# A change to a kernel

A Trainium2 kernel in raw Bass. Each change is traced through the code before it is run; then its result is given, and at the end why.

## The inputs

The reference program's inputs, by name, type and shape:

~~~text
x: float32 [6250, 128]
src: int32 [200000]
dst: int32 [200000]
edge_attr_16: float32 [200000, 16]
edge_weight: float32 [200000]
L0_gnn_w_q: float32 [128, 128]
L0_gnn_w_k: float32 [128, 128]
L0_gnn_w_v: float32 [128, 128]
L0_gnn_w_o: float32 [128, 128]
L0_gnn_b_o: float32 [128]
L1_gnn_W_rel: float32 [128, 128]
L1_gnn_b_rel: float32 [128]
L1_gnn_W_root: float32 [128, 128]
L2_gnn_W_self: float32 [2, 128, 128]
L2_gnn_b_self: float32 [2, 128]
L2_gnn_W_neigh: float32 [2, 128, 128]
L2_gnn_b_neigh: float32 [2, 128]
L2_gnn_layer_bias: float32 [2, 128]
L2_gnn_W_agg: float32 [128, 128]
L2_gnn_b_agg: float32 [128]
L3_gnn_W: float32 [4, 128, 32]
L3_gnn_a_l: float32 [4, 32, 1]
L3_gnn_a_r: float32 [4, 32, 1]
L3_gnn_bias: float32 [128]
~~~

## The kernel

This version passes the check below. Parts that the changes do not touch are left out, as marked.

~~~python
from contextlib import ExitStack
import concourse.bass as bass
from concourse import mybir
P = 128
N = 6250
E = 200000
D = 128
EDGE_ATTRS = 16
TILES = -(-E // P)
BLOCKS = -(-N // P)
GROUP = 7
GROUPS = BLOCKS // GROUP
TCOLS = -(-TILES // P)
AGG_W = 132
HEADS0, DH0 = 8, 16
HEADS3, DH3 = 4, 32
SCALE0 = DH0 ** -0.5
EPS = 1e-5
SLOPE = 0.2
ROW3 = HEADS3 * (DH3 + 2)
BIG = 1e38
PAIRS = BLOCKS * P // 2
BPAIRS = P // 2
HI2 = 2 * BLOCKS
SEG = HI2 + 2
NSEG = 3
ROUND = 16
BATCH = 8
CHUNK = P
BSTEPS = -(-(TILES + PAIRS) // ROUND) * ROUND
BROUNDS = BSTEPS // ROUND
BCHUNKS = -(-BSTEPS // CHUNK)
BCOLS = BCHUNKS * CHUNK
PER_LOOP = 2
LOOPS = (BCHUNKS - 1) // PER_LOOP
assert LOOPS * PER_LOOP == BCHUNKS - 1
BANK = 512
BANKS = 4
SLOTS = PAIRS + 2 * ROUND
FIELDS = 5
F_LO, F_Q, F_W, F_SIG, F_DST = range(FIELDS)
COUNTED, WEIGHTED, SIGMOID = range(NSEG)
KINDS = 4
R_CUR, R_NEXT, R_PREV, R_PLACE = range(KINDS)
WIN = 64
WSLOTS = WIN * P
WEDGES = WSLOTS - 1
WINDOWS = -(-E // WEDGES)
LAST_TILES = -(-(E - (WINDOWS - 1) * WEDGES + 1) // P)
TILES3 = (WINDOWS - 1) * WIN + LAST_TILES
STEPS3 = TILES3 + BLOCKS - 1
DEPTH = 3
ROWS3 = DEPTH * WIN
HALVES = P // WIN
TCOLS3 = -(-STEPS3 // P)
ROUNDS3 = (WINDOWS - 1) // DEPTH
PADN = E + 13000
RIGHT_N = P * 1664
STEP_KINDS = 5
S_ROW, S_CUR, S_NEXT, S_PREV, S_BLOCK = range(STEP_KINDS)
TAB_KINDS = 3
T_SRC, T_CARRY, T_PLACE = range(TAB_KINDS)
SUB = 8
HOTS = 2
assert ROUNDS3 * DEPTH == WINDOWS - 1 and HALVES * WIN == P and TCOLS3 * P >= WINDOWS * WIN
assert (TCOLS3 * HALVES - 1) * WEDGES + WSLOTS + 2 <= min(PADN, RIGHT_N + 2)
PAD_DST = 20000.0
assert GROUPS * GROUP == BLOCKS and TILES <= TCOLS * P
AGG2, HEADS = range(2)
PASSES = 2
L0, L1, L2A, L2B = range(4)
LAYER_SEG = (SIGMOID, COUNTED, WEIGHTED, WEIGHTED)
LAGS = (2, 1, 1, 1)
CRING = 3
ALU = mybir.AluOpType
ACT = mybir.ActivationFunctionType
AX = mybir.AxisListType.X
# ... lines 78 to 80 left out
DVE_ONLY = (mybir.EngineType.DVE,)
SP_ONLY = (mybir.EngineType.SP,)
PE_ONLY = (mybir.EngineType.PE,)
ACT_ONLY = (mybir.EngineType.Activation,)
def build(nc, x, src, dst, edge_attr, edge_weight, w, out):
    ctx = ExitStack()
    with ctx:
        def sb(name, shape, dt=F32):
            return ctx.enter_context(nc.sbuf_tensor(name, shape, dt))
        def sem(name):
            return ctx.enter_context(nc.semaphore(name))
        def dram(name, shape, dt=F32):
            return nc.dram_tensor(name, shape, dt, kind="Internal").ap()
# ... lines 94 to 107 left out
        X = sb("X", [P, BLOCKS, D])
        field = sb("field", [P, 2 * BLOCKS * D + 20608])
        H = field[:, 0:BLOCKS * D].rearrange("p (b f) -> p b f", f=D)
# ... lines 111 to 117 left out
        iota = sb("iota", [P, P])
        pidx = sb("pidx", [P, 1])
        ident = sb("ident", [P, P])
# ... lines 121 to 124 left out
        W_NAMES = ("q", "k", "v", "o", "rel", "root", "self0", "self1", "neigh0", "neigh1", "agg", "heads", "left", "right")
        B_NAMES = ("o", "rel", "self0", "neigh0", "layer0", "self1", "neigh1", "layer1", "agg", "out")
        params = sb("params", [P, len(W_NAMES) + len(B_NAMES), D])
        w_all = params[:, 0:len(W_NAMES), :]
        W = {k: w_all[:, i, :] for i, k in enumerate(W_NAMES)}
# ... lines 130 to 147 left out
        before = sb("before", [P, 3, BLOCKS])
# ... lines 149 to 170 left out
        def carve(base):
            at = [0]
            def piece(n):
                at[0] += n
                assert at[0] <= base.shape[-1], (at[0], base.shape)
                return base[:, at[0] - n:at[0]]
            return piece
        piece = carve(arena)
        attr_stage = piece(6 * P * EDGE_ATTRS)
        TR = piece(TCOLS * FIELDS * P).rearrange("p (c k e) -> p c k e", k=FIELDS, e=P)
        piece = carve(H2flat)
        edge_i = [piece(TCOLS * P).bitcast(I32) for _ in range(3)]
        flag_rows = piece(CHUNK)[0:BCHUNKS, :]
        tile_row, pair_row = (piece(2 * CHUNK)[0:BCHUNKS, :].rearrange("p (i s) -> p i s", i=2) for _ in range(2))
        pair_row_i = piece(KINDS * CHUNK)[0:BCHUNKS, :].bitcast(I32).rearrange("p (i s) -> p i s", i=KINDS)
        piece = carve(arena)
        evac = [piece(NSEG * ROUND * SEG).rearrange("p (w c) -> p w c", w=NSEG) for _ in range(2)]
        prod = [piece(BATCH * NSEG * SEG).rearrange("p (s c) -> p s c", s=BATCH) for _ in range(2)]
        place_hot = [piece(BATCH * P).rearrange("p (s c) -> p s c", s=BATCH) for _ in range(2)]
        step_stage = [piece(FIELDS * P).rearrange("p (k e) -> p k e", k=FIELDS) for _ in range(2)]
        step_tab = [piece(FIELDS * P).rearrange("p (k s) -> p k s", k=FIELDS) for _ in range(2)]
        piece = carve(arena)
        adj_in = [piece(BPAIRS * SEG).rearrange("p (g c) -> p g c", c=SEG) for _ in range(CRING)]
        piece = carve(work[:, :, :].rearrange("p i f -> p (i f)"))
        h_stage, yT, hT, vs, vsT, lin = ([piece(D) for _ in range(CRING)] for _ in range(6))
        kv = [piece(2 * D) for _ in range(CRING)]
        norm_b = [small[:, i, 0:12] for i in range(CRING)]
        head_score = [small[:, 3 + i, 0:HEADS0] for i in range(CRING)]
        piece = carve(arena)
        HT = piece(BLOCKS * ROW3).rearrange("p (b h f) -> p b h f", h=HEADS3, f=DH3 + 2)
        piece = carve(H2flat)
# ... lines 202 to 204 left out
        piece = carve(field[:, :])
        AGGX = piece((BLOCKS + 1) * AGG_W)
        AGG = AGGX[:, AGG_W:].rearrange("p (b f) -> p b f", f=AGG_W)
# ... lines 208 to 211 left out
        piece = carve(work[:, :, :].rearrange("p i f -> p (i f)"))
# ... lines 213 to 221 left out
        win_right = place_rows[0:WIN, 0:DEPTH * HEADS3, :].rearrange("p c e -> p (c e)").rearrange("p (i e h) -> p i e h", i=DEPTH, h=HEADS3)
        win_tab = cmp[:, 0:DEPTH * TAB_KINDS * WIN].rearrange("p (i k t) -> p i k t", i=DEPTH, k=TAB_KINDS)
        win_step = bank_rows[:, :, :, :].rearrange("p a k s -> p (a k s)")[:, 0:DEPTH * STEP_KINDS * WIN]\
            .rearrange("p (i k s) -> p i k s", i=DEPTH, k=STEP_KINDS)
        win_dst = small[:, :, :].rearrange("p i f -> p (i f)")[0:WIN, 0:DEPTH * (P + 2)].bitcast(I32)\
            .rearrange("p (i e) -> p i e", i=DEPTH)
        psum = ctx.enter_context(nc.psum_tensor("psum", [P, 8 * BANK], F32))
        ps = [psum[:, i * 2 * BANK:(i + 1) * 2 * BANK] for i in range(4)]
        banks = psum[:, 0:BANKS * BANK]
        ps_tab = [psum[:, 4 * BANK:5 * BANK], psum[:, 5 * BANK:5 * BANK + P]]
        ps_y = [psum[:, i * BANK:i * BANK + 2 * D] for i in range(CRING)]
        ps_t = psum[:, 3 * BANK:3 * BANK + D]
        ps_kv = psum[:, 4 * BANK:4 * BANK + 2 * D]
        ps_q = psum[:, 5 * BANK:5 * BANK + D]
        ps_o = psum[:, 6 * BANK:6 * BANK + D]
        ps_v = psum[:, 7 * BANK:7 * BANK + D]
        loaded_x = sem("loaded_x")
        loaded_edges = sem("loaded_edges")
        loaded_attr = [sem(f"loaded_attr{i}") for i in range(5)]
# ... lines 241 to 264 left out
        bank_rows_stored = sem("bank_rows_stored")
        bank_rows_loaded = sem("bank_rows_loaded")
        step_index_ready = sem("step_index_ready")
        bases_loaded = sem("bases_loaded")
        step_rows_landed = [sem(f"step_rows_landed{i}") for i in range(2)]
        chunk_open = sem("chunk_open")
        step_rows_shifted = sem("step_rows_shifted")
        step_rows_turned = sem("step_rows_turned")
        step_tab_ready = sem("step_tab_ready")
        banks_cleared = sem("banks_cleared")
        group_hot = sem("group_hot")
        batch_ready = sem("batch_ready")
        step_added = sem("step_added")
        pair_copied = sem("pair_copied")
        pairs_stored = [sem(f"pairs_stored{i}") for i in range(2)]
        adj_loaded = [sem(f"adj_loaded{i}") for i in range(CRING)]
        h_staged = sem("h_staged")
        h_turned = sem("h_turned")
        hT_copied = sem("hT_copied")
# ... lines 284 to 369 left out
        def tiled(a, width):
            yield slice(0, P), slice(0, fullc), a[0:fullc * P * P * width].rearrange("(c p e) -> p c e", p=P, e=P * width)
            yield slice(0, rest), fullc, a[fullc * P * P * width:full_tiles * P * width].rearrange("(p e) -> p e", e=P * width)
            yield slice(rest, rest + 1), fullc, a[full_tiles * P * width:].rearrange("(p e) -> p e", p=1)
        WLOADS = len(W) + len(bias)
        attr = edge_attr.rearrange("e a -> (e a)")
        EAW = P * EDGE_ATTRS
        LOGITS = TR[:, :, F_SIG, :]
        moments0 = cmp[:, 0:BLOCKS * 2].rearrange("p (b m) -> p b m", m=2)
        root0, scale0, shift0 = (cmp[:, BLOCKS * i:BLOCKS * (i + 1)] for i in (2, 3, 4))
        ATTR = [(slice(3 * i, 3 * i + 3), (i % 2) * 3 * EAW) for i in range(4)] + [(slice(12, 13), 0)]
        def grp_of(t, g):
            return t[:, bass.ds(g * GROUP, GROUP), :]
        def one(t, b):
            return t[:, b, :] if isinstance(b, int) else t[:, bass.ds(b, 1), :].rearrange("p a f -> p (a f)")
        def col(t, b):
            return t[:, b:b + 1] if isinstance(b, int) else t[:, bass.ds(b, 1)]
        def strided(a, first, *steps):
            return bass.AP(tensor=a.tensor, offset=first, ap=[list(s) for s in steps])
        def bank3(i):
            return psum[:, i * BANK:(i + 1) * BANK]
        ps_el, ps_alpha, ps_chain, ps_seam = (bank3(4 + i) for i in range(4))
        LAYER_H = ((H, H2), (H2, H), (H, H2), (H2, H))
        NB = BLOCKS
        def over_blocks(engine, layer, body):
            more = LAGS[layer]
            for b in range(CRING):
                body(b, b, 0)
            with engine.Fori(1, NB // CRING) as k:
                for j in range(CRING):
                    body(k * CRING + j, CRING + j, k)
            for b in range(NB - NB % CRING, NB + more):
                body(b, b, b // CRING)
        def ring(layer, j, back=0):
            return (layer * NB + j - back) % CRING
        TAB_LOADS = 7
        def span_of(a, w, n):
            view = strided(a, 0, [WEDGES, TCOLS3 * HALVES], [P, WIN], [1, n])
            return view[bass.ds(w, 1), :, :].rearrange("a p e -> (a p) e")
        def right_span(w):
            view = strided(right_edges, 0, [WEDGES * HEADS3, TCOLS3 * HALVES], [P * HEADS3, WIN], [1, P * HEADS3])
            return view[bass.ds(w, 1), :, :].rearrange("a p e -> (a p) e")
# ... lines 412 to 454 left out
            def load_banks(c, slot):
                sp.dma_start(bank_rows[:, slot, :, :],
                             bank_rows_d.rearrange("(a k) s -> a k s", a=1)[:, :, bass.ds(c * CHUNK, CHUNK)])\
                    .then_inc(bank_rows_loaded, 16)
# ... lines 459 to 492 left out
                def body(b, j, u):
                    if j >= NB:
                        return
                    n = b + layer * NB
                    slot = ring(layer, j)
                    sp.wait_ge(y_summed, n + 1)
                    at = b * (BPAIRS * SEG) + SEG
                    sp.dma_start(adj_in[slot].rearrange("p g c -> p (g c)"),
                                 rows_d[:, at:at + BPAIRS * SEG] if isinstance(b, int) else rows_d[:, bass.ds(at, BPAIRS * SEG)])\
                        .then_inc(adj_loaded[slot], 16)
# ... lines 503 to 511 left out
            def load_tab(w, i):
                sp.dma_start(win_tab[:, i, :, :].rearrange("p k t -> p (k t)"),
                             tab_d[bass.ds(w, 1), :, :, :].rearrange("a p k t -> (a p) (k t)")).then_inc(tab_loaded[i], 16)
                sp.dma_start(win_step[0:1, i, :, :],
                             step_d.rearrange("(a k) s -> a k s", a=1)[:, :, bass.ds(w * WIN, WIN)]).then_inc(step_loaded[i], 16)
            def load_edges(w, i):
                sp.dma_start(win_dst[:, i, :], span_of(dst_pad, w, P + 2)).then_inc(edges_loaded[i], 16)
                sp.dma_start(win_logw[:, i, :], span_of(logw_pad, w, P)).then_inc(edges_loaded[i], 16)
            def load_right(w, i):
                sp.dma_start(win_right[:, i, :, :].rearrange("p e h -> p (e h)"),
                             right_span(w)).then_inc(right_loaded[i], 16)
# ... lines 523 to 539 left out
            def reload(k, i, ahead, inputs):
                w = k * DEPTH + i
                sp.wait_ge(row_added, w * WIN + (WIN + ADDED3))
                sp.sem_inc(window_open, 1)
                sp.wait_ge(block_copied, w * WIN + (WIN + COPIED3))
                sp.sem_inc(window_open, 1)
                load_tab(w + ahead, i)
                if inputs:
                    load_edges(w + ahead, i)
                    load_right(w + ahead, i)
# ... lines 550 to 564 left out
        def _(pool):
# ... lines 566 to 629 left out
            def store_tab(kind, t):
                pool.dma_start(tab_w[:, :, :, kind, :].rearrange("e c h t -> e (c h) t"), t.rearrange("e (w t) -> e w t", t=WIN))\
                    .then_inc(tab_stored, 16)
# ... lines 633 to 659 left out
            for w_ in range(WINDOWS):
                pool.indirect_dma_start(out=right0[:, w_, :], out_offset=None, in_=right_table,
                                        in_offset=bass.IndirectOffsetOnAxis(ap=dst0[:, w_:w_ + 1], axis=0),
                                        bounds_check=BLOCKS * P - 1, oob_is_err=False).then_inc(right0_loaded, 16)
            pool.wait_ge(heads_stored, 16 * GROUPS)
            def gather_rows(k, i, n):
                pool.wait_ge(tab_loaded[i], k * 16 + 16)
                for t in range(n):
                    if t % SUB == 0:
                        pool.wait_ge(row_added, k * ROWS3 + (i * WIN + min(t + SUB, n)))
                        pool.sem_inc(window_open, 1)
                    pool.indirect_dma_start(out=rows3[:, (i * WIN + t) * ROW3:(i * WIN + t + 1) * ROW3], out_offset=None, in_=head_table,
                                            in_offset=bass.IndirectOffsetOnAxis(ap=win_tab[:, i, T_SRC, t:t + 1].bitcast(I32), axis=0))\
                        .then_inc(rows_landed[i], 16)
# ... lines 674 to 678 left out
        def _(act):
# ... lines 680 to 683 left out
            def root_of(g):
                act.wait_ge(norm_sum, g + (GROUPS + 1))
                act.activation(small[:, 3, 0:GROUP], moments[:, :, 1], ACT.Sqrt, bias=epst[:, 0:1]).then_inc(norm_root, 1)
            def normalise(g):
                act.wait_ge(norm_scaled, g + (GROUPS + 1))
                for j in range(GROUP):
                    ins = act.activation(one(H, g * GROUP + j), one(X, g * GROUP + j), ACT.Relu,
                                         bias=small[:, 5, j:j + 1], scale=small[:, 4, j:j + 1])
                ins.then_inc(normed, 1)
            def stage_group(g, p, ready, base):
                act.wait_ge(ready, g + (base + 1) if p == HEADS else g * GROUP + (base + GROUP))
                act.wait_ge(lin_transposed, g + (GROUPS * p + 1))
                at = g * GROUP
                src_ = H[:, at:at + GROUP, 0:D] if isinstance(g, int) else H[:, bass.ds(at, GROUP), 0:D]
                act.copy(stage, src_).then_inc(lin_staged, 1)
            def copy_turned(g, p):
                act.wait_ge(lin_transposed, g + (GROUPS * p + 2))
                act.wait_ge(lin_product, g + (GROUPS * p + 1))
                act.copy(turned.rearrange("p j f -> p (j f)"), ps[0][:, 0:GROUP * D]).then_inc(lin_turned, 1)
            def turn_agg2():
                stage_group(0, AGG2, block_written, NB)
# ... lines 705 to 715 left out
            def turn_heads():
                with act.Fori(0, GROUPS) as g:
                    stage_group(g, HEADS, normed, GROUPS)
                    copy_turned(g, HEADS)
# ... lines 720 to 722 left out
            with act.Fori(0, GROUPS) as g:
                for j in range(GROUP):
                    b = bass.ds(g * GROUP + j, 1)
                    ins = act.activation(one(H, g * GROUP + j), one(X, g * GROUP + j),
                                         ACT.Relu, bias=shift0[:, b], scale=scale0[:, b])
                ins.then_inc(normed, 1)
            act.wait_ge(logits_ready, 5)
            act.activation(TR[:, :, F_SIG, :], LOGITS, ACT.Sigmoid).then_inc(sigmoid_ready, 1)
            act.activation(small[:, 3, 0:1], epst[:, 0:1], ACT.Sqrt).then_inc(sqrt_loaded, 1)
            act.wait_ge(sqrt_loaded, 1)
            def take_tab(c, slot):
                act.wait_ge(step_rows_turned, c + 1)
                act.copy(step_tab[slot][:, 0:4, :], ps_tab[0].rearrange("p (k s) -> p k s", k=4))
                act.copy(step_tab[slot][:, 4, :], ps_tab[1]).then_inc(step_tab_ready, 1)
            def copy_pairs(k, n):
                for j in range(n):
                    slot, at = j // CHUNK, j % CHUNK
                    if at == 0:
                        act.wait_ge(bank_rows_loaded, k * (16 * PER_LOOP) + 16 * (slot + 1))
                        act.sem_inc(chunk_open, 1)
                    if j % 4 == 0:
                        _, bank = nc.values_load_multi_w_load_instructions(
                            bank_rows[0:1, slot, R_PREV, at:at + 4], engines=ACT_ONLY, min_val=0, max_val=(BANKS - 1) * BANK,
                            skip_runtime_bounds_check_because="a bank is one of BANKS by construction")
                        _, place = nc.values_load_multi_w_load_instructions(
                            bank_rows[0:1, slot, R_PLACE, at:at + 4], engines=ACT_ONLY, min_val=0, max_val=(ROUND - 1) * SEG,
                            skip_runtime_bounds_check_because="a round passes fewer than ROUND pairs by construction")
                    half = j // ROUND % 2
                    if j % ROUND == 0:
                        act.wait_ge(pairs_stored[half], k * (16 * NSEG * PER_LOOP * CHUNK // ROUND // 2)
                                    + 16 * NSEG * (j // ROUND // 2 + 1))
                    act.wait_ge(step_added, k * (PER_LOOP * CHUNK) + (j + ADDED0))
                    act.wait_ge(pair_copied, k * (PER_LOOP * CHUNK) + (j + COPIED0))
                    act.copy(evac[half][:, :, bass.ds(place[j % 4], SEG)],
                             banks[:, bass.ds(bank[j % 4], NSEG * SEG)].rearrange("p (w c) -> p w c", w=NSEG)).then_inc(pair_copied, 1)
                    if at == CHUNK * 3 // 4 and not isinstance(k, int):
                        take_tab(k * PER_LOOP + slot + 1, (slot + 1) % 2)
# ... lines 760 to 763 left out
            copy_pairs(LOOPS, BSTEPS - LOOPS * PER_LOOP * CHUNK)
            act.wait_ge(step_added, BSTEPS + ADDED0)
            act.wait_ge(logw_clipped, 1)
            act.activation(logw_t, logw_t, ACT.Ln).then_inc(logw_ready, 1)
            act.wait_ge(logw_ready, 1)
            act.dma_start(logw_pad[1:1 + E].rearrange("(p e) -> p e", p=125), logw_t).then_inc(logw_stored, 16)
            def blocks_of(layer):
                source, target = LAYER_H[layer]
                lag = LAGS[layer]
                def stage_block(b, j):
                    if layer == L0:
                        act.wait_ge(normed, GROUPS)
                    elif layer == L2B:
                        act.wait_ge(block_written, b + 1)
                    else:
                        act.wait_ge(block_normed, b + ((layer - 1) * NB + 1 + CRING))
                    act.copy(h_stage[ring(layer, j)], one(source, b)).then_inc(h_staged, 1)
                def body(b, j, u):
                    n = b + layer * NB
                    if j == 0:
                        stage_block(0, 0)
                    if layer == L0 and 1 <= j <= NB:
                        act.wait_ge(kvq_ready, n)
                        act.copy(kv[ring(layer, j, 1)], ps_kv).then_inc(kv_copied, 1)
                    if j < NB:
                        act.wait_ge(h_turned, n + 1)
                        act.copy(hT[ring(layer, j)], ps_t).then_inc(hT_copied, 1)
                    if layer == L0 and j == lag:
                        act.wait_ge(tab_stored, 32)
# ... lines 793 to 802 left out
                    if layer == L0 and 1 <= j <= NB:
                        act.wait_ge(vs_turned, n)
                        act.copy(vsT[ring(layer, j, 1)], ps_v).then_inc(vsT_copied, 1)
                over_blocks(act, layer, body)
            for layer in range(4):
# ... lines 808 to 812 left out
            def weights(k, i, n):
                w = k * DEPTH + i
                act.wait_ge(exponents_ready, w + 1)
                act.activation(score[0:n, :, :], score[0:n, :, :], ACT.Exp).then_inc(alphas_ready, 1)
                act.wait_ge(alphas_turned, w + 1)
                act.copy(alpha[:, :, 0:n], ps_alpha[:, 0:HEADS3 * WIN].rearrange("p (h t) -> p h t", h=HEADS3)[:, :, 0:n])\
                    .then_inc(alphas_copied, 1)
            def copy_blocks(k, i, first, n):
                w = k * DEPTH + i
                act.wait_ge(step_loaded[i], k * 16 + 16)
                act.sem_inc(window_open, 1)
                for j in range(n):
# ... lines 825 to 833 left out
                    act.wait_ge(block_copied, w * WIN + (j + COPIED3))
                    act.copy(AGGX[:, bass.ds(at[j % 4], AGG_W)], banks[:, bass.ds(bank[j % 4], AGG_W)]).then_inc(block_copied, 1)
            act.sem_inc(block_copied, COPIED3)
            act.wait_ge(lin_used, GROUPS * PASSES + 1)
# ... lines 838 to 845 left out
            last_bank = (BLOCKS - 1) % BANKS * BANK
            act.copy(AGG[:, BLOCKS - 1, :], banks[:, last_bank:last_bank + AGG_W]).then_inc(block_copied, 1)
        @block.tensor
        def _(pe):
# ... lines 850 to 854 left out
            pe.wait_ge(tiles_counted, 1)
            pe.matmul(ps[3][0:BCHUNKS, 0:1], tri[0:BCHUNKS, 0:BCHUNKS], tile_row[:, 0, CHUNK - 1:CHUNK], start=True, stop=True)\
                .then_inc(tiles_summed, 1)
            pe.wait_ge(tile_row_ready, 1)
            pe.transpose(ps[3][:, BANK:BANK + BCHUNKS], tile_row[:, 1, :], ident[0:BCHUNKS, 0:BCHUNKS]).then_inc(tile_row_turned, 1)
            def turn_step_rows(c, slot):
                pe.wait_ge(step_rows_shifted, c + 1)
                if not (isinstance(c, int) and c == 0):
                    pe.wait_ge(step_tab_ready, c)
                for i in range(FIELDS):
                    mm = pe.transpose(ps_tab[i // 4][:, i % 4 * P:(i % 4 + 1) * P], step_stage[slot][:, i, :], ident[:, :])
                mm.then_inc(step_rows_turned, 1)
            def add_steps(k, n):
                for j in range(n):
                    slot, at = j // CHUNK, j % CHUNK
                    if at == 0:
                        pe.wait_ge(bank_rows_loaded, k * (16 * PER_LOOP) + 16 * (slot + 1))
                        pe.sem_inc(chunk_open, 1)
                    if j % 4 == 0:
                        _, cur = nc.values_load_multi_w_load_instructions(
                            bank_rows[0:1, slot, R_CUR, at:at + 4], engines=PE_ONLY, min_val=0, max_val=(BANKS - 1) * BANK,
                            skip_runtime_bounds_check_because="a bank is one of BANKS by construction")
                        _, after = nc.values_load_multi_w_load_instructions(
                            bank_rows[0:1, slot, R_NEXT, at:at + 4], engines=PE_ONLY, min_val=0, max_val=(BANKS - 1) * BANK,
                            skip_runtime_bounds_check_because="a bank is one of BANKS by construction")
                    pe.wait_ge(pair_copied, k * (PER_LOOP * CHUNK) + (j - 1 + COPIED0))
                    pe.matmul(banks[:, bass.ds(after[j % 4], 2)], zero_b[:, :], zero_b[:, 0:2], start=True, stop=True,
                              skip_group_check=True)
                    if j % BATCH == 0:
                        pe.wait_ge(batch_ready, k * (PER_LOOP * CHUNK // BATCH) + (j // BATCH + 1))
                    buf = j // BATCH % 2
                    pe.matmul(banks[:, bass.ds(cur[j % 4], NSEG * SEG)], place_hot[buf][:, j % BATCH, :], prod[buf][:, j % BATCH, :],
                              start=False, stop=True, skip_group_check=True).then_inc(step_added, 1)
                    if at == CHUNK // 2 and not isinstance(k, int):
                        turn_step_rows(k * PER_LOOP + slot + 1, (slot + 1) % 2)
            turn_step_rows(0, 0)
            pe.wait_ge(banks_cleared, 1)
            pe.matmul(banks[:, 0:2], zero_b[:, :], zero_b[:, 0:2], start=True, stop=True, skip_group_check=True)
            with pe.Fori(0, LOOPS) as k:
                add_steps(k, PER_LOOP * CHUNK)
            add_steps(LOOPS, BSTEPS - LOOPS * PER_LOOP * CHUNK)
            pe.wait_ge(loaded_w, 16 * WLOADS)
            pe.wait_ge(pair_copied, BSTEPS + COPIED0)
            def blocks_of(layer):
                source = LAYER_H[layer][0]
                lag = LAGS[layer]
                def wait_source(hi):
                    if layer == L2B:
                        pe.wait_ge(block_written, hi + 1)
                    elif layer != L0:
                        pe.wait_ge(block_normed, (layer - 1) * NB + hi + 1 + CRING)
                    elif hi == 0:
                        pe.wait_ge(normed, GROUPS)
                def sums(j, first, end):
                    slot = ring(layer, j)
                    for hi in range(first, end):
                        if j == 0:
                            wait_source(hi)
                        mm = pe.matmul(ps_y[slot][:, 0:D], source[:, hi, :], adj_in[slot][:, :, 2 * hi:2 * hi + 2],
                                       start=(hi == 0), stop=(hi == NB - 1))
                    return mm
                def products_of(n, j):
# ... lines 917 to 926 left out
                    if layer == L1:
                        pe.matmul(ps_o, yT[back], W["rel"], start=True, stop=False)
                        pe.matmul(ps_o, hT[back], W["root"], start=False, stop=True).then_inc(o_ready, 1)
                    else:
                        i = layer - L2A
                        pe.matmul(ps_q, hT[back], W[f"self{i}"], start=True, stop=True)
                        pe.matmul(ps_o, yT[back], W[f"neigh{i}"], start=True, stop=True).then_inc(o_ready, 1)
                def body(b, j, u):
# ... lines 935 to 946 left out
                    if j < NB:
                        pe.wait_ge(h_staged, n + 1)
                        pe.wait_ge(hT_copied, n + DONE0)
                        pe.transpose(ps_t, h_stage[slot], ident[:, :]).then_inc(h_turned, 1)
                        mm = sums(j, NB // 2, NB)
                        if layer == L0:
                            mm = pe.matmul(ps_y[slot][:, D:2 * D], ones[:, :], adj_in[slot][:, :, HI2:SEG], start=True, stop=True)
                        mm.then_inc(y_summed, 1)
                    if layer == L0 and 1 <= j <= NB:
                        pe.wait_ge(vs_ready, n)
                        pe.wait_ge(vsT_copied, n - 1 + DONE0)
                        pe.transpose(ps_v, vs[ring(layer, j, 1)], ident[:, :]).then_inc(vs_turned, 1)
                over_blocks(pe, layer, body)
            def transposes(g, p):
                pe.wait_ge(lin_staged, g + (GROUPS * p + 2))
                pe.wait_ge(lin_turned, g + (GROUPS * p + 1))
                for j in range(GROUP):
                    mm = pe.transpose(ps[0][:, j * D:(j + 1) * D], stage[:, j, :], ident[:, :])
                mm.then_inc(lin_transposed, 1)
            def products(g, p, weights):
                pe.wait_ge(lin_turned, g + (GROUPS * p + 2))
                pe.wait_ge(lin_used, g + (GROUPS * p + 1))
                for i, m in enumerate(weights):
                    n = m.shape[-1]
                    for j in range(GROUP):
                        mm = pe.matmul(ps[1 + i][:, j * n:(j + 1) * n], turned[:, j, :], m[:, :], start=True, stop=True)
                    if p == HEADS and i == 0:
                        mm.then_inc(head_values, 1)
                mm.then_inc(lin_product, 1)
            def linear(p, weights):
                with pe.Fori(0, GROUPS) as g:
                    transposes(g, p)
                    products(g, p, weights)
            def starts():
                pe.wait_ge(cnt_ready, 1)
                pe.matmul(ps[2][:, 0:BLOCKS], tri[:, :], cnt[:, :], start=True, stop=True)
                pe.matmul(ps[2][:, BANK:BANK + BLOCKS], ones[:, :], cnt[:, :], start=True, stop=True).then_inc(starts_summed, 1)
            def tables():
                flat = psum[:, :]
                pe.wait_ge(passed_ready, 1)
                n = TCOLS3 * (BLOCKS - 1)
                for first in range(0, n, BANK):
                    mm = pe.matmul(ps[3][:, first:min(n, first + BANK)], ones[:, :], cmp[:, first:min(n, first + BANK)], start=True, stop=True)
                mm.then_inc(passed_summed, 1)
                pe.wait_ge(src_ready, 1)
                for c in range(TCOLS3):
                    mm = pe.transpose(flat[:, c * P:(c + 1) * P], turned_t[:, c * P:(c + 1) * P], ident[:, :])
                mm.then_inc(src_turned, 1)
                pe.wait_ge(carry_mask_ready, 1)
                for c in range(TCOLS3):
                    at = 4 * BANK + c * P
                    mm = pe.transpose(flat[:, at:at + P], src_t[:, c * P:(c + 1) * P], ident[:, :])
                mm.then_inc(carry_mask_turned, 1)
                pe.wait_ge(tab_src_ready, 1)
                pe.wait_ge(tab_carry_ready, 1)
            def places():
                pe.wait_ge(place_shifted, 1)
                pe.wait_ge(yT_copied, 4 * NB + YT0)
                pe.wait_ge(hT_copied, 4 * NB + DONE0)
                for c in range(TCOLS3):
                    mm = pe.transpose(psum[:, c * P:(c + 1) * P], place_rows[:, c, :], ident[:, :])
                mm.then_inc(place_turned, 1)
                pe.wait_ge(tab_place_ready, 1)
            tables()
# ... lines 1011 to 1021 left out
            def turn_window(k, i, n):
# ... lines 1023 to 1026 left out
                for h in range(HEADS3):
                    mm = pe.transpose(ps_el[0:n, h * P:(h + 1) * P], tiles[:, :, h], ident[:, :])
                mm.then_inc(scores_turned, 1)
                pe.wait_ge(carries_ready, w + 1)
                pe.sem_inc(window_open, 1)
# ... lines 1032 to 1050 left out
            def add_rows(k, i, tiles, steps, first=0):
# ... lines 1052 to 1054 left out
                for t in range(0, steps, SUB):
# ... lines 1056 to 1065 left out
                    for j in range(t, min(steps, t + SUB)):
# ... lines 1067 to 1080 left out
                        pe.matmul(banks[:, bass.ds(cur[j % 4], AGG_W)], hot3[:, t // SUB % HOTS, j % SUB, :],
                                  rows3[:, bass.ds(row[j % 4], ROW3)].rearrange("p (h f) -> p h f", h=HEADS3)[:, :, 0:DH3 + 1],
                                  start=False, stop=True, skip_group_check=True).then_inc(row_added, 1)
            with pe.Fori(0, ROUNDS3) as k:
                for i in range(DEPTH):
# ... lines 1086 to 1091 left out
        def _(dve):
            done = [0]
            class Chain:
                def __init__(self, per=0, g=None, first=0):
                    self.base, self.n, self.per, self.g = done[0] - per * first, 0, per, g
                def then(self, ins):
                    ins.then_inc(ve, 1)
                    self.n += 1
                    if self.g is None:
                        done[0] += 1
                        dve.wait_ge(ve, self.base + self.n)
                    else:
                        dve.wait_ge(ve, self.g * self.per + (self.base + self.n))
                def close(self, rounds=GROUPS):
                    assert self.n == self.per
                    done[0] += self.per * rounds
            def bc(a, n):
                return a.rearrange("p (j a) -> p j a", a=1).to_broadcast([P, a.shape[-1], n])
            def grp(t, g, w=D):
                return t[:, bass.ds(g * GROUP, GROUP), 0:w]
            def pg(i, w=D):
                return ps[i][:, 0:GROUP * w].rearrange("p (j f) -> p j f", f=w)
            def rowbc(t):
                return t.rearrange("p (a f) -> p a f", a=1).to_broadcast([P, GROUP, D])
# ... lines 1116 to 1133 left out
            def by_tile(a):
                return a.rearrange("p (c e) -> p c e", e=P)
# ... lines 1136 to 1150 left out
            dve.sem_inc(tile_rows_ready, 1)
            def stats_of(first, end):
                with dve.Fori(first, end) as g:
                    c = Chain(3, g, first)
# ... lines 1155 to 1181 left out
                def in_rounds(a):
                    return a.rearrange("p (r s) -> p r s", s=ROUND)
# ... lines 1184 to 1218 left out
                    dve.sem_inc(norm_scaled, GROUPS)
            c = Chain()
            dve.wait_ge(loaded_w, 16 * WLOADS)
            for i in range(2):
                c.then(dve.tensor_tensor(bsum[:, i, :], bias[f"self{i}"][:, :], bias[f"neigh{i}"][:, :], ALU.add))
                c.then(dve.tensor_tensor(bsum[:, i, :], bsum[:, i, :], bias[f"layer{i}"][:, :], ALU.add))
            dve.wait_ge(tile_rows_stored, 32)
            for i in range(2):
                c.then(dve.memset(evac[i], 0.0))
                c.then(dve.memset(prod[i][:, :, HI2:SEG], 0.0))
                c.then(dve.memset(prod[i][:, :, SEG + HI2:2 * SEG], 0.0))
            dve.sem_inc(banks_cleared, 2)
            def shift_rows(c_, slot, u=0):
                dve.wait_ge(step_rows_landed[slot], 16 if isinstance(c_, int) else u * 16 + 16)
                for i, field in enumerate((F_Q, F_DST)):
                    t = step_stage[slot][:, field, :]
                    ins = dve.tensor_scalar(t, t, col(step_off[:, i, :], c_), None, ALU.add)
                ins.then_inc(step_rows_shifted, 1)
            def make_steps(k, n):
                for i in range(n // BATCH):
                    slot, at = i * BATCH // CHUNK, i * BATCH % CHUNK
                    hot, pr, tab = place_hot[i % 2], prod[i % 2], step_tab[slot]
                    if at == 0:
                        dve.wait_ge(step_tab_ready, k * PER_LOOP + (slot + 1))
                    dve.wait_ge(step_added, k * (PER_LOOP * CHUNK) + (i * BATCH - BATCH + ADDED0))
                    def per_step(field, m):
                        return tab[:, field, at:at + BATCH].rearrange("p (s a) -> p s a", a=1).to_broadcast([P, BATCH, m])
                    def counting(m):
                        return iota[:, 0:m].rearrange("p (a m) -> p a m", a=1).to_broadcast([P, BATCH, m])
                    first = pr[:, :, 0:HI2]
                    dve.tensor_tensor(first, counting(HI2), per_step(F_Q, HI2), ALU.is_equal).then_inc(group_hot, 1)
                    dve.tensor_tensor(hot, counting(P), per_step(F_LO, P), ALU.is_equal)
                    dve.tensor_tensor(pr[:, :, 2 * SEG + HI2:3 * SEG], counting(2), per_step(F_DST, 2), ALU.is_equal)
                    dve.wait_ge(group_hot, k * (PER_LOOP * CHUNK // BATCH) + (i + 1))
                    for seg, field in ((WEIGHTED, F_W), (SIGMOID, F_SIG)):
                        ins = dve.tensor_tensor(pr[:, :, seg * SEG:seg * SEG + HI2], first, per_step(field, HI2), ALU.mult)
                    ins.then_inc(batch_ready, 1)
                    if at == CHUNK // 4 and not isinstance(k, int):
                        shift_rows(k * PER_LOOP + slot + 1, (slot + 1) % 2, k + slot)
            shift_rows(0, 0)
            with dve.Fori(0, LOOPS) as k:
                make_steps(k, PER_LOOP * CHUNK)
            make_steps(LOOPS, BSTEPS - LOOPS * PER_LOOP * CHUNK)
            def tables():
                c = Chain()
                nb = BLOCKS - 1
                def by3(a):
                    return a.rearrange("p (c e) -> p c e", c=TCOLS3)
                def over(a, n):
                    return a.rearrange("p (c a) -> p c a", a=1).to_broadcast([P, a.shape[-1], n])
                def under(a, n):
                    return a.rearrange("p (a b) -> p a b", a=1).to_broadcast([P, n, a.shape[-1]])
# ... lines 1271 to 1313 left out
            def blocks_of(layer):
                source, target = LAYER_H[layer]
                lag = LAGS[layer]
                def normalise(c, m, at, b):
                    dve.wait_ge(block_normed, m + 1)
                    dve.sem_inc(norm_stats, 1)
                    c.then(dve.bn_stats(at[:, 0:6], one(X, b)))
                    dve.sem_inc(norm_stats, 1)
                    c.then(dve.bn_aggr(at[:, 6:8], at[:, 0:6]))
                    dve.sem_inc(block_sum, 1)
                    dve.wait_ge(block_root, m + 1)
                    c.then(dve.reciprocal(at[:, 9:10], at[:, 8:9]))
                    c.then(dve.scalar_tensor_tensor(out=at[:, 10:11], in0=at[:, 6:7], scalar=-1.0, in1=at[:, 9:10],
                                                    op0=ALU.mult, op1=ALU.mult))
                    dve.sem_inc(block_scaled, 1)
# ... lines 1329 to 1365 left out
                def take_sums(c, n, b, s):
                    dve.wait_ge(y_summed, n + 1 + SUMMED0)
                    if layer == L0:
                        c.then(dve.tensor_tensor(yT[s], ps_y[s][:, D:2 * D], ident[:, :], ALU.mult))
                        c.then(dve.tensor_reduce(col(cnt, b), yT[s], AX, ALU.add))
                    if layer in (L0, L1):
                        c.then(dve.tensor_copy(yT[s], ps_y[s][:, 0:D]))
                    else:
                        dve.wait_ge(hT_copied, n + 1 + DONE0)
                        c.then(dve.tensor_tensor(yT[s], ps_y[s][:, 0:D], hT[s], ALU.add))
                    dve.sem_inc(yT_copied, 1)
                PER = CRING * {L0: 5 + 6 + 3, L1: 6 + 1, L2A: 4 + 1, L2B: 3 + 1}[layer]
# ... lines 1378 to 1414 left out
            def shift_places():
                c = Chain()
                dve.wait_ge(place_landed, 16 * TCOLS3)
                c.then(dve.tensor_tensor(place_rows[:, :, :], place_rows[:, :, :],
                                         step_low[:, :].rearrange("p (c a) -> p c a", a=1).to_broadcast([P, TCOLS3, P]), ALU.add))
                c.then(dve.memset(right0[:, :, :], 0.0))
                dve.sem_inc(right0_ready, 1)
                dve.sem_inc(place_shifted, 1)
            def places():
                c = Chain()
                dve.wait_ge(place_turned, 1)
                c.then(dve.tensor_copy(place_t[:, :], psum[:, 0:TCOLS3 * P]))
                dve.sem_inc(tab_place_ready, 1)
# ... lines 1428 to 1433 left out
            def products(p, g):
                dve.wait_ge(lin_product, g + (GROUPS * p + 2))
# ... lines 1436 to 1479 left out
                def heads_of(a):
                    return a.rearrange("p (a e) -> p a e", a=1).to_broadcast([n, HEADS3, a.shape[-1]])
# ... lines 1482 to 1505 left out
                def forward(source):
                    c.then(dve.tensor_tensor_scan(fwd_f[0:n, :], keep[:, 0:HEADS3 * P], source[0:n, :], -BIG, ALU.min, ALU.max))
                def backward():
                    c.then(dve.tensor_tensor_scan(bwd_f[0:n, ::-1], keep[:, 1:HEADS3 * P + 1][:, ::-1], fwd_f[0:n, ::-1], -BIG,
                                                  ALU.min, ALU.max))
# ... lines 1511 to 1538 left out
            def right0_of(w, n):
                return right0[0:n, w, :] if isinstance(w, int) else right0[0:n, bass.ds(w, 1), :].rearrange("p a h -> p (a h)")
# ... lines 1541 to 1555 left out
            OPS = 26
# ... lines 1557 to 1587 left out
def kernel(**inputs):
# ... lines 1589 to 1591 left out
    def a(name):
        return np.asarray(inputs[name])
# ... lines 1594 to 1608 left out
    aps = {k: nc.dram_tensor(f"in_{k}", v.shape, mybir.dt.from_np(v.dtype), kind="ExternalInput").ap()
           for k, v in arrays.items()}
    out = nc.dram_tensor("out", (N, D), F32, kind="ExternalOutput").ap()
# ... lines 1612 to 1615 left out
~~~

## The check

Each version is built for the chip and then run in the instruction-level simulator with its race detector on. The run must end, and the outputs must be finite and agree with the reference within bounds. A version can fail by a data race, a semaphore race, a deadlock, NaN or inf, wrong values, a read of memory that it has not written, or a refusal by the build. The simulator fills memory that was never written with NaN and refuses most reads of bytes that still belong to an earlier tile.

## Change 1, to the kernel above

~~~diff
--- before.py
+++ after.py
@@ -38,7 +38,10 @@
 BANKS = 4
 SLOTS = PAIRS + 2 * ROUND
 FIELDS = 5
-F_LO, F_Q, F_W, F_SIG, F_DST = range(FIELDS)
+F_LO, F_Q, F_DST, F_W, F_SIG = range(FIELDS)
+PLAIN = 3
+PARTS = 3
+TAB_FIELDS = PLAIN + 2 * PARTS
 COUNTED, WEIGHTED, SIGMOID = range(NSEG)
 KINDS = 4
 R_CUR, R_NEXT, R_PREV, R_PLACE = range(KINDS)
@@ -185,10 +188,12 @@
         pair_row_i = piece(KINDS * CHUNK)[0:BCHUNKS, :].bitcast(I32).rearrange("p (i s) -> p i s", i=KINDS)
         piece = carve(arena)
         evac = [piece(NSEG * ROUND * SEG).rearrange("p (w c) -> p w c", w=NSEG) for _ in range(2)]
-        prod = [piece(BATCH * NSEG * SEG).rearrange("p (s c) -> p s c", s=BATCH) for _ in range(2)]
-        place_hot = [piece(BATCH * P).rearrange("p (s c) -> p s c", s=BATCH) for _ in range(2)]
+        prod = [piece(BATCH * (1 + 2 * PARTS) * SEG // 2).bitcast(BF16).rearrange("p (c s) -> p c s", s=BATCH) for _ in range(2)]
+        place_hot = [piece(BATCH * P // 2).bitcast(BF16).rearrange("p (c s) -> p c s", s=BATCH) for _ in range(2)]
         step_stage = [piece(FIELDS * P).rearrange("p (k e) -> p k e", k=FIELDS) for _ in range(2)]
-        step_tab = [piece(FIELDS * P).rearrange("p (k s) -> p k s", k=FIELDS) for _ in range(2)]
+        step_tab = [piece(TAB_FIELDS * P // 2).bitcast(BF16).rearrange("p (k s) -> p k s", k=TAB_FIELDS) for _ in range(2)]
+        iota_b = piece(P * BATCH // 2).bitcast(BF16).rearrange("p (c s) -> p c s", s=BATCH)
+        step_rest = piece(2 * P).rearrange("p (k s) -> p k s", k=2)
         piece = carve(arena)
         adj_in = [piece(BPAIRS * SEG).rearrange("p (g c) -> p g c", c=SEG) for _ in range(CRING)]
         piece = carve(work[:, :, :].rearrange("p i f -> p (i f)"))
@@ -228,7 +233,7 @@
         psum = ctx.enter_context(nc.psum_tensor("psum", [P, 8 * BANK], F32))
         ps = [psum[:, i * 2 * BANK:(i + 1) * 2 * BANK] for i in range(4)]
         banks = psum[:, 0:BANKS * BANK]
-        ps_tab = [psum[:, 4 * BANK:5 * BANK], psum[:, 5 * BANK:5 * BANK + P]]
+        ps_tab = [psum[:, 4 * BANK:4 * BANK + PLAIN * P], psum[:, 5 * BANK:5 * BANK + 2 * P]]
         ps_y = [psum[:, i * BANK:i * BANK + 2 * D] for i in range(CRING)]
         ps_t = psum[:, 3 * BANK:3 * BANK + D]
         ps_kv = psum[:, 4 * BANK:4 * BANK + 2 * D]
@@ -271,6 +276,8 @@
         step_rows_shifted = sem("step_rows_shifted")
         step_rows_turned = sem("step_rows_turned")
         step_tab_ready = sem("step_tab_ready")
+        step_parts_taken = sem("step_parts_taken")
+        part_ready = sem("part_ready")
         banks_cleared = sem("banks_cleared")
         group_hot = sem("group_hot")
         batch_ready = sem("batch_ready")
@@ -732,8 +739,8 @@
             act.wait_ge(sqrt_loaded, 1)
             def take_tab(c, slot):
                 act.wait_ge(step_rows_turned, c + 1)
-                act.copy(step_tab[slot][:, 0:4, :], ps_tab[0].rearrange("p (k s) -> p k s", k=4))
-                act.copy(step_tab[slot][:, 4, :], ps_tab[1]).then_inc(step_tab_ready, 1)
+                act.copy(step_tab[slot][:, PLAIN:PLAIN + 2, :], ps_tab[1].rearrange("p (k s) -> p k s", k=2))
+                act.copy(step_tab[slot][:, 0:PLAIN, :], ps_tab[0].rearrange("p (k s) -> p k s", k=PLAIN)).then_inc(step_tab_ready, 1)
             def copy_pairs(k, n):
                 for j in range(n):
                     slot, at = j // CHUNK, j % CHUNK
@@ -861,8 +868,10 @@
                 pe.wait_ge(step_rows_shifted, c + 1)
                 if not (isinstance(c, int) and c == 0):
                     pe.wait_ge(step_tab_ready, c)
+                    pe.wait_ge(step_parts_taken, c)
                 for i in range(FIELDS):
-                    mm = pe.transpose(ps_tab[i // 4][:, i % 4 * P:(i % 4 + 1) * P], step_stage[slot][:, i, :], ident[:, :])
+                    at = i % PLAIN * P
+                    mm = pe.transpose(ps_tab[i // PLAIN][:, at:at + P], step_stage[slot][:, i, :], ident[:, :])
                 mm.then_inc(step_rows_turned, 1)
             def add_steps(k, n):
                 for j in range(n):
@@ -883,8 +892,14 @@
                     if j % BATCH == 0:
                         pe.wait_ge(batch_ready, k * (PER_LOOP * CHUNK // BATCH) + (j // BATCH + 1))
                     buf = j // BATCH % 2
-                    pe.matmul(banks[:, bass.ds(cur[j % 4], NSEG * SEG)], place_hot[buf][:, j % BATCH, :], prod[buf][:, j % BATCH, :],
-                              start=False, stop=True, skip_group_check=True).then_inc(step_added, 1)
+                    hot, pr = place_hot[buf][:, :, j % BATCH], prod[buf][:, :, j % BATCH]
+                    pe.matmul(banks[:, bass.ds(cur[j % 4], NSEG * SEG)], hot, pr[:, 0:NSEG * SEG],
+                              start=False, stop=True, skip_group_check=True)
+                    for part in range(1, PARTS):
+                        col0 = (1 + 2 * part) * SEG
+                        mm = pe.matmul(banks[:, SEG:][:, bass.ds(cur[j % 4], 2 * SEG)], hot, pr[:, col0:col0 + 2 * SEG],
+                                       start=False, stop=True, skip_group_check=True)
+                    mm.then_inc(step_added, 1)
                     if at == CHUNK // 2 and not isinstance(k, int):
                         turn_step_rows(k * PER_LOOP + slot + 1, (slot + 1) % 2)
             turn_step_rows(0, 0)
@@ -1225,8 +1240,8 @@
             dve.wait_ge(tile_rows_stored, 32)
             for i in range(2):
                 c.then(dve.memset(evac[i], 0.0))
-                c.then(dve.memset(prod[i][:, :, HI2:SEG], 0.0))
-                c.then(dve.memset(prod[i][:, :, SEG + HI2:2 * SEG], 0.0))
+                c.then(dve.memset(prod[i], 0.0))
+            c.then(dve.tensor_copy(iota_b, iota[:, :].rearrange("p (c s) -> p c s", s=1).to_broadcast([P, P, BATCH])))
             dve.sem_inc(banks_cleared, 2)
             def shift_rows(c_, slot, u=0):
                 dve.wait_ge(step_rows_landed[slot], 16 if isinstance(c_, int) else u * 16 + 16)
@@ -1234,25 +1249,36 @@
                     t = step_stage[slot][:, field, :]
                     ins = dve.tensor_scalar(t, t, col(step_off[:, i, :], c_), None, ALU.add)
                 ins.then_inc(step_rows_shifted, 1)
+            def split_parts(chunk, slot):
+                tab = step_tab[slot]
+                whole = ps_tab[1].rearrange("p (k s) -> p k s", k=2)
+                dve.wait_ge(step_tab_ready, chunk + 1)
+                dve.tensor_tensor(step_rest, whole, tab[:, PLAIN:PLAIN + 2, :], ALU.subtract).then_inc(step_parts_taken, 1)
+                dve.wait_ge(step_parts_taken, chunk + 1)
+                dve.tensor_copy(tab[:, PLAIN + 2:PLAIN + 4, :], step_rest).then_inc(part_ready, 1)
+                dve.wait_ge(part_ready, chunk * 3 + 1)
+                dve.tensor_tensor(step_rest, step_rest, tab[:, PLAIN + 2:PLAIN + 4, :], ALU.subtract).then_inc(part_ready, 1)
+                dve.wait_ge(part_ready, chunk * 3 + 2)
+                dve.tensor_copy(tab[:, PLAIN + 4:PLAIN + 6, :], step_rest).then_inc(part_ready, 1)
+                dve.wait_ge(part_ready, chunk * 3 + 3)
             def make_steps(k, n):
                 for i in range(n // BATCH):
                     slot, at = i * BATCH // CHUNK, i * BATCH % CHUNK
                     hot, pr, tab = place_hot[i % 2], prod[i % 2], step_tab[slot]
                     if at == 0:
-                        dve.wait_ge(step_tab_ready, k * PER_LOOP + (slot + 1))
+                        split_parts(k * PER_LOOP + slot, slot)
                     dve.wait_ge(step_added, k * (PER_LOOP * CHUNK) + (i * BATCH - BATCH + ADDED0))
                     def per_step(field, m):
-                        return tab[:, field, at:at + BATCH].rearrange("p (s a) -> p s a", a=1).to_broadcast([P, BATCH, m])
-                    def counting(m):
-                        return iota[:, 0:m].rearrange("p (a m) -> p a m", a=1).to_broadcast([P, BATCH, m])
-                    first = pr[:, :, 0:HI2]
-                    dve.tensor_tensor(first, counting(HI2), per_step(F_Q, HI2), ALU.is_equal).then_inc(group_hot, 1)
-                    dve.tensor_tensor(hot, counting(P), per_step(F_LO, P), ALU.is_equal)
-                    dve.tensor_tensor(pr[:, :, 2 * SEG + HI2:3 * SEG], counting(2), per_step(F_DST, 2), ALU.is_equal)
+                        return tab[:, field, at:at + BATCH].rearrange("p (a s) -> p a s", a=1).to_broadcast([P, m, BATCH])
+                    first = pr[:, 0:HI2, :]
+                    dve.tensor_tensor(first, iota_b[:, 0:HI2, :], per_step(F_Q, HI2), ALU.is_equal).then_inc(group_hot, 1)
+                    dve.tensor_tensor(hot, iota_b, per_step(F_LO, P), ALU.is_equal)
+                    dve.tensor_tensor(pr[:, SIGMOID * SEG + HI2:(SIGMOID + 1) * SEG, :], iota_b[:, 0:2, :], per_step(F_DST, 2), ALU.is_equal)
                     dve.wait_ge(group_hot, k * (PER_LOOP * CHUNK // BATCH) + (i + 1))
-                    for seg, field in ((WEIGHTED, F_W), (SIGMOID, F_SIG)):
-                        ins = dve.tensor_tensor(pr[:, :, seg * SEG:seg * SEG + HI2], first, per_step(field, HI2), ALU.mult)
-                    ins.then_inc(batch_ready, 1)
+                    parts = pr[:, SEG:, :].rearrange("p (k c) s -> p k c s", c=SEG)[:, :, 0:HI2, :]
+                    dve.tensor_tensor(parts, first.rearrange("p (a c) s -> p a c s", a=1).to_broadcast([P, 2 * PARTS, HI2, BATCH]),
+                                      tab[:, PLAIN:, at:at + BATCH].rearrange("p k (a s) -> p k a s", a=1)
+                                      .to_broadcast([P, 2 * PARTS, HI2, BATCH]), ALU.mult).then_inc(batch_ready, 1)
                     if at == CHUNK // 4 and not isinstance(k, int):
                         shift_rows(k * PER_LOOP + slot + 1, (slot + 1) % 2, k + slot)
             shift_rows(0, 0)
~~~

### Trace

1. Diff in order.
 - Field order becomes LO 0, Q 1, DST 2, W 3, SIG 4. PLAIN=3, PARTS=3, TAB_FIELDS=9.
 - Arena: `prod`, `place_hot` and `step_tab` become bf16, batch index innermost; `iota_b` and `step_rest` are new.
 - `ps_tab`: 384 columns of bank 4, 256 columns of bank 5.
 - Semaphores `step_parts_taken` and `part_ready` are new.
 - ACT `take_tab`: bank 5 into fields 3..4, then bank 4 into fields 0..2.
 - PE `turn_step_rows`: one more wait, new split. `add_steps`: three matmuls per step, `step_added` on the last.
 - DVE: whole `prod` memset, `iota_b` copy, `split_parts`, rewritten batch body.

2. Numbers. BLOCKS=49, HI2=98, SEG=100. TILES=1563, PAIRS=3136, BSTEPS=4704, BCHUNKS=37, LOOPS=18. The tail has 4704-36*128=96 steps.

3. Does the arena hold it? In fp32 columns: evac 2*4800=9600; prod 2*(8*7*100/2)=5600; hot 2*512=1024; stage 2*640=1280; tab 2*(9*64)=1152; iota_b 512; step_rest 256. The sum is 19424, against 19008 before. The earlier carve of the same arena takes 6*128*16=12288 plus TR 13*5*128=8320, that is 20608, and `piece` asserts the limit. 19424 fits, and no SBUF is added.

4. Do the new pieces collide in time with other arena tenants? TR covers columns 12288..20608. DVE executes `dve.wait_ge(tile_rows_stored, 32)` before the `prod` memsets and the `iota_b` copy. `step_tab` (17504..18656) is first written by ACT after `step_rows_turned`, which needs `step_rows_shifted`, issued by DVE after that wait. `adj_in[2]` later covers 12800..19200, over iota_b and part of step_rest. The first adj load follows the row stores; their wait is left out, but the rows come from evac copies, which need `step_added`, which needs `batch_ready`, attached to the last DVE operation of each batch. The new buffers have their last read before that.

5. Field reorder. `shift_rows` and LOGITS go by name: `shift_rows` uses F_Q and F_DST, LOGITS uses F_SIG. Stage rows carry all FIELDS. PE: i=0..2 goes to `ps_tab[0]` at 0, 128, 256; i=3,4 goes to `ps_tab[1]` at 0, 128, so W and SIG. ACT copies two into tab 3..4 and three into tab 0..2. The producers of TR are left out.

6. Is rounding F_LO, F_Q and F_DST to bf16 harmful? LO is 0..127, exact in 8 significant bits. The comparisons for Q need 0..97 and for DST 0..1. Integers up to 256 stay exact, larger ones round to at least 256, and negatives stay negative, so none can round into a match if the fields are integers, as equality with iota needs. `iota_b` 0..127 is exact. This closes.

7. Are the three parts complete? Part 0 = bf16(w) by ACT. `step_rest = whole - part0`, exact in fp32. Part 1 = bf16(rest), then rest -= part 1, part 2 = bf16(rest): 24 bits. Products with 0/1 are exact in bf16, and PSUM sums in fp32. Values agree to fp32 level. Tab order: 3 W0, 4 SIG0, 5 W1, 6 SIG1, 7 W2, 8 SIG2.

8. Prod layout. `pr[:, SEG:, :]` with c=100 gives k=6 segments starting at 100, 200, ..., 600, matching W0, SIG0, W1, SIG1, W2, SIG2, hence WEIGHTED=1 and SIGMOID=2. Flags go to 298..299; the multiply writes only 0:98 of each segment, so they survive. Columns 98..99, 198..199, 398..399 and so on stay zero from `dve.memset(prod[i], 0.0)`. Part 1: col0=300, reads 300..499; part 2: col0=500, reads 500..699. Both land at cur+100..cur+299; zeros at 498..499 and 698..699 leave the flags alone.

9. Bounds and accumulation. cur is at most 1536; 1536+300=1836<2048, and in the sliced view of 1948 columns 1536+200=1736 fits. Each stays in its bank (offset 299<512). The Trainium skill (PSUM page) says that a matmul without `first_mm` overwrites where bits are clear and adds where set. The `zero_b` start on `after` clears the bank and sets two columns holding zero. The first matmul then writes 300 columns, and parts 1 and 2 add to bits just set. Moving 300 and 200 columns are within 512; both operands are bf16, output fp32.

10. Is step 10's operand legal on the DVE? The multiply: out k step 800, c step 8, s step 1; in0 k step 0; in1 k step 128, c step 0, s step 1. Three free dimensions, within the three 3-D patterns the Trainium skill (scalar operands and state page) names for the two-tensor form. All start at partition 0. The subtraction has one PSUM input and one SBUF input, with fp32 output in SBUF, legal. `tensor_copy` into bf16 in SBUF is legal. BF16 itself is in left-out lines 78 to 80; unseen.

11. Split semaphores. Chunk 0: wait step_tab_ready 1; subtract raises parts_taken to 1; copy raises part_ready to 1; subtract to 2; copy to 3; each is waited for. Chunk 17: 52, 53, 54. Chunk 36: 109, 110, 111. Only DVE increments them, one at a time. Chunk c+1's first write of `step_rest` follows the wait for chunk c's last copy. The parts are read by the multiply after wait 3.

12. PSUM bank 5 now has another reader. Does PE overwrite it too early? `turn_step_rows(c)` waits `step_tab_ready >= c` and `step_parts_taken >= c`, so chunks 0..c-1 are taken by both. ACT and DVE on bank 5 together? ACT reads bank 5 first, then bank 4 with the increment; ACT is strict FIFO, and DVE waits for that increment. ACT's next bank-5 read needs `step_rows_turned`, which is behind parts_taken. No collision.

13. Deadlock? At step 64 of chunk 0, PE turns chunk 1, needing parts_taken 1. DVE raised it at the start of chunk 0, before the first batch_ready that PE has already consumed. The same holds at chunk 35 turning 36. The tail turns nothing, and DVE splits chunk 36 with step_tab_ready 37, raised by ACT at step 96 of chunk 35. No cycle.

14. Tab slot reuse. ACT writes slot (c+1)%2 at step 96 of chunk c, after waiting for step_added inside chunk c; this implies that DVE finished chunk c-1. DVE's parts for chunk c+1 follow that ACT write. Closed.

15. Hot/prod reuse. Batch i waits for step_added i*8-8, thus batches up to i-2 on the same buffer are complete. The increment sits on the third matmul, and matmuls complete in program order, so all three reads are done. `hot` writes all 128*8 elements. `first` is read after group_hot; the hot and flag writes precede the multiply on the FIFO engine, whose increment PE waits for.

16. Chain counts: memsets and the copy number five against six; the Chain with g=None counts dynamically. `banks_cleared` still gets 2. Two semaphores are added; the total is not visible.

17. Weighing. No fault follows from the printed lines. The riskiest new access is the DVE read of `ps_tab[1]` in `split_parts`, closed by `pe.wait_ge(step_parts_taken, c)` and ACT's bank order. Left over are unseen users of the field order, BF16's definition and the semaphore total. The forecast is a pass.

Verdict before the run: it passes the check (chance of passing: 85 in 100).

### Result

The version passed the check. It also gave the right result on a Trainium2 chip.

## Why change 1 passed

A near version deadlocked:

~~~text
DeadlockException: Deadlock detected!
simulate(): machine quiescent with 10 timeline(s) still parked — deadlock:
  The program has branches, so an instruction said to be still to come may never run.
  Core 0: ACT is stuck at I-4335 (TensorCopy, kernel.py:742): step_rows_turned (Sem139) is 1 and must be >= 2. Everything found on this core that adds to it has run; PE I-14731 (Matmult, kernel.py:874) is the last in program order.
  Core 0: PL is stuck at I-981 (RegisterMove, just before kernel.py:633): step_rows_turned (Sem139) is 1 and must be >= 2. Everything found on this core that adds to it has run; PE I-14731 (Matmult, kernel.py:874) is the last in program order.
[cut]
~~~

From that version to this one:

~~~diff
--- before.py
+++ after.py
@@ -897,6 +897,6 @@
                               start=False, stop=True, skip_group_check=True)
                     for part in range(1, PARTS):
-                        at = (1 + 2 * part) * SEG
-                        mm = pe.matmul(banks[:, SEG:][:, bass.ds(cur[j % 4], 2 * SEG)], hot, pr[:, at:at + 2 * SEG],
+                        col0 = (1 + 2 * part) * SEG
+                        mm = pe.matmul(banks[:, SEG:][:, bass.ds(cur[j % 4], 2 * SEG)], hot, pr[:, col0:col0 + 2 * SEG],
                                        start=False, stop=True, skip_group_check=True)
                     mm.then_inc(step_added, 1)
~~~

The new matmul loop sits between two uses of `at` in `add_steps`. Each step sets `slot, at = j // CHUNK, j % CHUNK`, and after the matmuls the generator tests `if at == CHUNK // 2 and not isinstance(k, int)`. Only that branch calls `turn_step_rows` beyond the initial `turn_step_rows(0, 0)`. The passing version keeps the test true at 64 by naming the column offset `col0`.

The near version assigned `at = (1 + 2 * part) * SEG`, which is 300 and then 500. At the test `at` was 500 on every step, never 64, so the generated PE program held no turn after chunk 0. The message agrees: `step_rows_turned` is 1, must be >= 2, and every PE increment found has run. The stuck ACT copy is likely `take_tab` for chunk 1, which waits for `c + 1` = 2. PL waits for the same value; its lines are left out.

The rule comes from the code: a Python name rebound in an inner loop changes a later build-time test. With 64 reached, the turn of chunk c waits for `step_tab_ready` and `step_parts_taken` >= c, and DVE raises the latter at the start of chunk c-1, before that chunk's batches. The order holds.

The trace in hindsight. The forecast was right. Step 13 decided it: PE turns chunk 1 at step 64 of chunk 0, and no wait closes a cycle. It took for granted that `at` still holds `j % CHUNK` there. Step 8 used `col0` = 300 and 500 without noting that the name leaves `at` alone, so the place where the near version broke was passed over rather than closed. Steps 4, 5 and 16 rested partly on left-out lines (store waits, TR producers, the semaphore total), as did step 10 on the definition of BF16; the passing run settles these for the build and simulator, and the right result on the chip supports it.

To carry over. When a change adds an inner loop or local names to a Python function that generates instructions, check that no name it assigns is tested later in the same iteration, since a rebound index can silently drop the instructions that raise a semaphore.
